# Splitting the channel-norm normalise step over ScalarE, VectorE and GpSimd

A Trainium2 kernel in raw Bass, reviewed for correctness before it was run.

## The reference

~~~python
import numpy as np
import jax
import jax.numpy as jnp
def _softmax(x, axis=-1):
    return jax.nn.softmax(x, axis=axis)
def _gelu(x):
    return jax.nn.gelu(x, approximate=True)
def _silu(x):
    return jax.nn.silu(x)
def _sigmoid(x):
    return jax.nn.sigmoid(x)
def _layernorm(x, axis=-1, eps=1e-5):
    m = jnp.mean(x, axis=axis, keepdims=True)
    v = jnp.var(x, axis=axis, keepdims=True)
    return (x - m) / jnp.sqrt(v + eps)
def _scatter_add(tgt, idx, src, axis=0):
    return tgt.at[idx].add(src)
def _segment_sum(src, seg, n):
    return jax.ops.segment_sum(src, seg, n)
kernel_name = 'mk_metaformer_d1_conv_nhwc96_1182cf'
def setup_inputs(seed: int = 0):
    np.random.seed(seed)
    _w = jnp.asarray
    def _rec_inputs():
        import jax
        import jax.numpy as jnp
        _gk = jax.random.key(seed)
        x = 0.0001108 + 1 * jax.random.normal(jax.random.fold_in(_gk, 1), (32, 112, 112, 96), jnp.float32)
        return x
    x = _rec_inputs()
    def _L0_conv_setup():
        import jax, jax.numpy as jnp
        import numpy as np
        CH = 96
        key = jax.random.key(seed)
        x = jax.random.normal(key, (32, 112, 112, CH), dtype=jnp.float32)
        base = jnp.array([[1.0, 0.0, -1.0], [0.0, 1.0, 0.0], [-1.0, 0.0, 1.0]], dtype=jnp.float32)
        kernel = jnp.tile(base[:, :, None, None], (1, 1, 1, CH))
        return {'x': x, 'kernel': kernel}
    _L0_conv_all = _L0_conv_setup()
    _L0_conv_in = {k: v for k, v in _L0_conv_all.items() if k in ('kernel', )}
    del _L0_conv_all
    def _L0_ffn_setup():
        import jax, jax.numpy as jnp
        import numpy as np
        def _float_quantize(x, exp_bits, man_bits):
            bias = 2 ** (exp_bits - 1) - 1
            _, e = jnp.frexp(x)
            e = e - 1
            e = jnp.maximum(e, 1 - bias)
            scale = jnp.exp2((e - man_bits).astype(x.dtype))
            q = jnp.round(x / scale) * scale
            max_val = jnp.asarray((2.0 - 2.0 ** (-man_bits)) * 2.0 ** bias, x.dtype)
            q = jnp.where(jnp.abs(q) > max_val, jnp.sign(q) * jnp.inf, q)
            return jnp.where(x == 0, jnp.zeros_like(x), q)
        EXP_MUL, MAN_MUL = (5, 2)
        EXP_ACC, MAN_ACC = (5, 10)
        q_mul = lambda x: _float_quantize(x, EXP_MUL, MAN_MUL)
        q_acc = lambda x: _float_quantize(x, EXP_ACC, MAN_ACC)
        def _qlinear(x, W, b):
            y = q_acc(jnp.einsum('bsk,nk->bsn', q_mul(x), q_mul(W)))
            return q_acc(y + q_mul(b))
        key = jax.random.key(seed)
        ks = jax.random.split(key, 5)
        n_embd, hidden = (96, 4 * 96)
        B, S = (16, 4096)
        s_in = 1.0 / np.sqrt(n_embd)
        s_h = 1.0 / np.sqrt(hidden)
        return {'x': jax.random.normal(ks[0], (B, S, n_embd), jnp.float32), 'W1': jax.random.normal(ks[1], (hidden, n_embd), jnp.float32) * s_in, 'b1': jax.random.normal(ks[2], (hidden,), jnp.float32) * s_in, 'W2': jax.random.normal(ks[3], (n_embd, hidden), jnp.float32) * s_h, 'b2': jax.random.normal(ks[4], (n_embd,), jnp.float32) * s_h}
    _L0_ffn_all = _L0_ffn_setup()
    _L0_ffn_in = {k: v for k, v in _L0_ffn_all.items() if k in ('W1', 'b1', 'W2', 'b2', )}
    del _L0_ffn_all
    return {
        "x": x,
        "L0_conv_kernel": _L0_conv_in["kernel"],
        "L0_ffn_W1": _L0_ffn_in["W1"],
        "L0_ffn_b1": _L0_ffn_in["b1"],
        "L0_ffn_W2": _L0_ffn_in["W2"],
        "L0_ffn_b2": _L0_ffn_in["b2"],
    }
def reference(x, L0_conv_kernel, L0_ffn_W1, L0_ffn_b1, L0_ffn_W2, L0_ffn_b2):
    import jax
    import jax.numpy as jnp
    def _L0_conv_ref(x, kernel):
        import jax, jax.numpy as jnp
        import numpy as np
        CH = 96
        y = jax.lax.conv_general_dilated(x, kernel, window_strides=(1, 1), padding='SAME', dimension_numbers=('NHWC', 'HWIO', 'NHWC'), feature_group_count=CH)
        return y + x
    def _L0_ffn_ref(x, W1, b1, W2, b2):
        import jax, jax.numpy as jnp
        import numpy as np
        def _float_quantize(x, exp_bits, man_bits):
            bias = 2 ** (exp_bits - 1) - 1
            _, e = jnp.frexp(x)
            e = e - 1
            e = jnp.maximum(e, 1 - bias)
            scale = jnp.exp2((e - man_bits).astype(x.dtype))
            q = jnp.round(x / scale) * scale
            max_val = jnp.asarray((2.0 - 2.0 ** (-man_bits)) * 2.0 ** bias, x.dtype)
            q = jnp.where(jnp.abs(q) > max_val, jnp.sign(q) * jnp.inf, q)
            return jnp.where(x == 0, jnp.zeros_like(x), q)
        EXP_MUL, MAN_MUL = (5, 2)
        EXP_ACC, MAN_ACC = (5, 10)
        q_mul = lambda x: _float_quantize(x, EXP_MUL, MAN_MUL)
        q_acc = lambda x: _float_quantize(x, EXP_ACC, MAN_ACC)
        def _qlinear(x, W, b):
            y = q_acc(jnp.einsum('bsk,nk->bsn', q_mul(x), q_mul(W)))
            return q_acc(y + q_mul(b))
        h = jax.nn.relu(_qlinear(x, W1, b1))
        y = _qlinear(h, W2, b2)
        return y
    def _gn(v, G=32, eps=1e-5):
        B_, H_, W_, C_ = v.shape
        g = v.reshape(B_, H_, W_, G, C_ // G)
        m = jnp.mean(g, axis=(1, 2, 4), keepdims=True)
        s = jnp.var(g, axis=(1, 2, 4), keepdims=True)
        return ((g - m) / jnp.sqrt(s + eps)).reshape(v.shape)
    def _ln_c(v, eps=1e-6):
        m = jnp.mean(v, axis=-1, keepdims=True)
        s = jnp.var(v, axis=-1, keepdims=True)
        return (v - m) / jnp.sqrt(s + eps)
    def _ln_t(v, eps=1e-5):
        m = jnp.mean(v, axis=-1, keepdims=True)
        s = jnp.var(v, axis=-1, keepdims=True)
        return (v - m) / jnp.sqrt(s + eps)
    def _to_tokens(v):
        B_, H_, W_, C_ = v.shape
        return v.reshape(B_, H_ * W_, C_)
    def _from_tokens(t, like):
        return t.reshape(like.shape)
    x = x + _L0_conv_ref(_ln_c(x), L0_conv_kernel)
    t = _to_tokens(x)
    t = t + _L0_ffn_ref(_ln_t(t), L0_ffn_W1, L0_ffn_b1, L0_ffn_W2, L0_ffn_b2)
    x = _from_tokens(t, x)
    return x
_drawn_inputs = setup_inputs
def setup_inputs(seed=0):
    import zlib
    import numpy as np
    out = dict(_drawn_inputs(seed))
    spreads = {}
    factors = {'L0_ffn_b2': 4.08}
    for name, (base, spread) in spreads.items():
        noise = np.random.default_rng([zlib.crc32(name.encode()), seed]).standard_normal(out[name].shape)
        drawn = base * np.exp(spread * noise) if base else spread * noise
        out[name] = jnp.asarray(drawn.astype(out[name].dtype))
    for name, factor in factors.items():
        out[name] = (out[name] * factor).astype(out[name].dtype)
    return out
~~~

## The kernel before

This version passed the check below.

~~~python
from contextlib import ExitStack
import concourse.bass as bass
from concourse import mybir
F32 = mybir.dt.float32
F16 = mybir.dt.float16
BF16 = mybir.dt.bfloat16
F8 = mybir.dt.float8e5
I16 = mybir.dt.int16
U16 = mybir.dt.uint16
ALU = mybir.AluOpType
ACT = mybir.ActivationFunctionType
DY = 3
DX = 3
PAIR = 2
CG = 1
TAPS = PAIR * DX
IMGS = 2
CW = 8
HALF = CW // 2
BAND_RING = 3
NORM_RING = 2
FFN_RING = 7
ACT_COLS = 6
EPS_C = 1e-6
EPS_T = 1e-5
ROUND8 = 2.0 ** 31
def metaformer(nc, x, conv_kernel, w1, b1, w2, b2, bands, out):
    B, H, W, C = x.shape
    HID = w1.shape[0]
    P = 128
    J = HID // P
    CHUNKS = W // CW
    UNIT = IMGS * CHUNKS
    GROUPS = C // PAIR
    NB = C * DX
    TOK = CW * H
    assert W % CW == 0 and C % PAIR == 0 and HID % P == 0 and HALF * H <= 512 and PAIR * IMGS * W <= 512
    assert B % IMGS == 0 and 2 * GROUPS % BAND_RING == 0
    assert 2 * UNIT % NORM_RING == 0 and 2 * UNIT % FFN_RING == 0
    with ExitStack() as ctx:
        def sb(name, shape, dt):
            return ctx.enter_context(nc.sbuf_tensor(name, shape, dt))
        def ps(name, shape, dt=F32):
            return ctx.enter_context(nc.psum_tensor(name, shape, dt))
        def sem(name):
            return ctx.enter_context(nc.semaphore(name))
        images = sb("images", [H, 2, IMGS, C, W], F32)
        xf = sb("xf", [P, FFN_RING, CW, C], F32)
        xn = sb("xn", [H, NORM_RING, CW, C], F32)
        band_ring = sb("band_ring", [H, BAND_RING, TAPS, H], F32)
        hid = sb("hid", [P, 2, J * TOK + P - H], F16)
        xt = sb("xt", [P, 2, TOK // 2], U16)
        xq = sb("xq", [H, 2, HALF, P], BF16)
        y = sb("y", [H, 2, CW, C], F16)
        w1t = sb("w1t", [C, HID], F16)
        w2t = sb("w2t", [P, J, C], F16)
        b1q = sb("b1q", [P, J], F32)
        b2q = sb("b2q", [H, C], F16)
        ident = sb("ident", [P, P], BF16)
        stats = sb("stats", [H, 2, 2, CW, 3], F32)
        std = sb("std", [H, 2, 2, CW], F32)
        rstd = sb("rstd", [H, 2, CW], F32)
        neg_mean = sb("neg_mean", [H, 2, CW], F32)
        eps = sb("eps", [H, 2], F32)
        conv_ps = ps("conv_ps", [P, 2, 512])
        hid_ps = ps("hid_ps", [P, 2, 2, 512])
        xt_ps = ps("xt_ps", [P, 1024], BF16)
        y_ps = ps("y_ps", [P, 512])
        rstd_t = xt_ps[0:H, 512:512 + 2 * CW].bitcast(F32)
        xq_8 = xq[:, :, :, :].bitcast(F8).rearrange("p b v (c o) -> p b v c o", o=2)
        xt_8 = xt[:, :, :].bitcast(F8).rearrange("p b (v h o) -> p b v o h", v=HALF, o=2)
        STAGED_FROM = UNIT
        QUARTERS = 4
        QGROUPS = GROUPS // QUARTERS
        QB = NB // QUARTERS
        band_stage = images[:, 1, :, :, :].rearrange("p i c w -> p (i c w)")[:, 0:2 * QB * H] \
            .rearrange("p (s g n h) -> p s g n h", s=2, g=QGROUPS, h=H)
        xf_flat = xf[:, :, :, :].rearrange("p r w c -> p (r w c)")
        free = [0]
        def staged(parts, n):
            a = xf_flat[0:parts, free[0]:free[0] + n]
            free[0] += n
            assert free[0] <= FFN_RING * CW * C
            return a
        ones = staged(H, 2 * H)
        PARTS = 3
        part_rows = [slice(32 * k, 32 * k + DY) for k in range(PARTS)]
        KP = 32 * (PARTS - 1) + DY
        shift = staged(KP, H).bitcast(BF16)
        is_centre = staged(KP, 1)
        taps_in = staged(KP, NB)
        taps = staged(KP, NB)
        part = staged(KP, NB).bitcast(BF16)[:, 0:NB]
        taps_16 = staged(KP, NB).bitcast(BF16)[:, 0:NB]
        w1f = staged(P, J * C).rearrange("p (j c) -> p j c", j=J)
        w2f = staged(C, HID)
        w_16 = staged(P, HID).bitcast(BF16)[:, 0:HID]
        w_8 = staged(P, HID).bitcast(F8)[:, 0:HID]
        b1_in = staged(P, J)
        b1_8 = staged(P, J).bitcast(F8)[:, 0:J]
        b2_in = staged(H, C)
        b2_8 = staged(H, C).bitcast(F8)[:, 0:C]
        SETUP_COLS = 4
        SETUPS = H // SETUP_COLS
        STEP_SETUPS = 5
        band_ps = [bank[0:H, 0:SETUP_COLS * QB] for bank in
                   (conv_ps[:, 0], conv_ps[:, 1], y_ps, *(hid_ps[:, k, u] for k in range(2) for u in range(2)))]
        BANKS = len(band_ps)
        w1_in, w2_in, small_in, taps_sem = sem("w1_in"), sem("w2_in"), sem("small_in"), sem("taps_in")
        consts = sem("consts")
        prep = sem("prep")
        w_mm, w_copied = sem("w_mm"), sem("w_copied")
        band_mm = sem("band_mm")
        band_col = [sem("band_col_dve"), sem("band_col_act")]
        bands_out = [sem(f"bands_out{i}") for i in range(QUARTERS)]
        xn_in = [sem(f"xn_in{i}") for i in range(NORM_RING)]
        xf_in = [sem(f"xf_in{i}") for i in range(FFN_RING)]
        x_out = [sem(f"x_out{i}") for i in range(FFN_RING)]
        band_in = [sem(f"band_in{i}") for i in range(BAND_RING)]
        conv_mm, conv_saved, with_conv = sem("conv_mm"), sem("conv_saved"), sem("with_conv")
        stats_t_done, std_t_done, rstd_t_done = sem("stats_t_done"), sem("std_t_done"), sem("rstd_t_done")
        stats_c_done, std_c_done, rstd_c_done = sem("stats_c_done"), sem("std_c_done"), sem("rstd_c_done")
        neg_done = sem("neg_done")
        normed = [sem("normed_act"), sem("normed_dve")]
        xq_done, xt_mm, xt_copied = sem("xq_done"), sem("xt_mm"), sem("xt_copied")
        hid_mm, hid_cast, hid_biased, hid_quant = sem("hid_mm"), sem("hid_cast"), sem("hid_biased"), sem("hid_quant")
        y_mm, y_cast, y_biased, summed = sem("y_mm"), sem("y_cast"), sem("y_biased"), sem("summed")
        LOOP = 2 * UNIT
        CONV_AT = -UNIT - 1
        NORM_AT = -LOOP - 2
        LOOP_AT = 5
        TOTAL = B * CHUNKS
        LAST = max(0, (TOTAL - LOOP - 4 - LOOP_AT) // LOOP)
        END = TOTAL + 3
        def ffn_in(t):
            return 0 <= t < TOTAL
        def norm_in(t):
            return 0 <= t + LOOP < TOTAL
        def conv_channels(t):
            m, k = divmod(t - CONV_AT, UNIT)
            return range(C * k // UNIT, C * (k + 1) // UNIT) if 0 <= m < B // IMGS else range(0)
        def saved_in(t, lo, hi):
            return [ch // PAIR for ch in conv_channels(t)[lo:hi] if ch % PAIR == PAIR - 1]
        def wait(eng, s, n):
            if not (isinstance(n, int) and n <= 0):
                eng.wait_ge(s, n)
        def chunk_at(e):
            k = e % CHUNKS
            return (e // UNIT) % 2, e // CHUNKS % IMGS, slice(CW * k, CW * k + CW)
        def dma_count(r, e, ring, per=LOOP):
            return (per // ring) * 16 * r + 16 * (e // ring + 1)
        def setups(c, t):
            n = STEP_SETUPS * (t - NORM_AT)
            return range(n, min(n + STEP_SETUPS, QUARTERS * SETUPS)) if c == t and n >= 0 else range(0)
        def run(eng, step):
            for c in range(NORM_AT - 1, LOOP_AT):
                step(0, c, c)
            if LAST:
                with eng.Fori(0, LAST) as r:
                    for c in range(LOOP_AT, LOOP_AT + LOOP):
                        step(r, c, c)
            for c in range(LOOP_AT, END - LOOP * LAST):
                step(LAST, c, LOOP * LAST + c)
        with nc.Block() as block:
            @block.gpsimd
            def _(pool):
                for i, v in enumerate((EPS_T, EPS_C)):
                    op = pool.memset(eps[:, i:i + 1], v)
                op.then_inc(consts, 1)
                pool.memset(ones, 1.0).then_inc(consts, 1)
                pool.memset(ident[:, :], 1.0).then_inc(consts, 1)
                pool.memset(shift, 0.0).then_inc(consts, 1)
                pool.memset(taps_16, 0.0).then_inc(consts, 1)
                pool.wait_ge(consts, 5)
                for k, rows in enumerate(part_rows):
                    if k:
                        pool.wait_ge(consts, 5 + 2 * k)
                    pool.affine_select(out=shift[rows, :], in_=ones[rows, :], pattern=[[1, 2 * H]],
                                       compare_op=ALU.is_equal, fill=0.0, base=-(H - 2),
                                       channel_multiplier=-1).then_inc(consts, 1)
                    pool.affine_select(out=is_centre[rows, :], in_=ones[rows, 0:1], pattern=[[1, 1]],
                                       compare_op=ALU.is_equal, fill=0.0, base=1,
                                       channel_multiplier=-1).then_inc(consts, 1)
                pool.wait_ge(consts, 11)
                pool.affine_select(out=ident[:, :], in_=ident[:, :], pattern=[[1, P]], compare_op=ALU.is_equal,
                                   fill=0.0, base=0, channel_multiplier=-1).then_inc(consts, 1)
                pool.memset(xq[:, :, :, C:P], 0.0).then_inc(consts, 1)
                pool.memset(hid[:, :, J * TOK:], 0.0).then_inc(consts, 1)
                def add_conv(r, e):
                    b, i, cols = chunk_at(e)
                    if e % UNIT == 0:
                        wait(pool, conv_saved, GROUPS * (2 * r + e // UNIT + 1))
                    pool.wait_ge(xf_in[e % FFN_RING], dma_count(r, e, FFN_RING))
                    x2 = xf[0:H, e % FFN_RING]
                    pool.tensor_tensor(x2, x2, images[:, b, i, :, cols].rearrange("p c w -> p w c"), ALU.add).then_inc(with_conv, 1)
                def add_ffn(r, e):
                    wait(pool, y_biased, LOOP * r + e + 1)
                    res = xf[0:H, e % FFN_RING]
                    pool.tensor_tensor(res, res, y[:, e % 2], ALU.add).then_inc(summed, CW)
                def step(r, c, t):
                    if ffn_in(t - 3):
                        add_ffn(r, c - 3)
                    if ffn_in(t + 2):
                        add_conv(r, c + 2)
                run(pool, step)
            @block.sync
            def _(sp):
                for rows in part_rows:
                    sp.dma_start(taps_in[rows, :].rearrange("p (d c) -> p d c", d=DX),
                                 conv_kernel.rearrange("y x i c -> y x (i c)")).then_inc(taps_sem, 16)
                sp.dma_start(w1f, w1.rearrange("(j p) c -> p j c", p=P)).then_inc(w1_in, 16)
                with nc.allow_non_contiguous_dma(reason="384 biases, once"):
                    sp.dma_start(b1_in[:, :], b1.rearrange("(j p) -> p j", p=P)).then_inc(small_in, 16)
                sp.dma_start(b2_in, b2.rearrange("(a c) -> a c", a=1).broadcast_to([H, C])).then_inc(small_in, 16)
                sp.dma_start(w2f, w2).then_inc(w2_in, 16)
                def chunk_of(dram, r, e):
                    n, cols = e // CHUNKS, chunk_at(e)[2]
                    if isinstance(r, int):
                        return dram[2 * IMGS * r + n, :, cols, :]
                    return dram[bass.ds(2 * IMGS * r + n, 1), :, cols, :].rearrange("b h w c -> (b h) w c")
                def load_xf(r, e):
                    sp.dma_start(xf[0:H, e % FFN_RING], chunk_of(x, r, e)).then_inc(xf_in[e % FFN_RING], 16)
                def store(r, e):
                    wait(sp, summed, CW * (LOOP * r + e + 1))
                    sp.dma_start(chunk_of(out, r, e), xf[0:H, e % FFN_RING]).then_inc(x_out[e % FFN_RING], 16)
                def load_xn(r, n):
                    for s in normed:
                        wait(sp, s, LOOP * r + n - NORM_RING + 1)
                    sp.dma_start(xn[:, n % NORM_RING], chunk_of(x, r, n)).then_inc(xn_in[n % NORM_RING], 16)
                def load_bands(r, c, t):
                    for ch in conv_channels(t):
                        if ch % PAIR == 0:
                            n = GROUPS * ((c - CONV_AT) // UNIT) + ch // PAIR
                            wait(sp, conv_mm, 2 * GROUPS * r + n - BAND_RING + 1)
                            sp.dma_start(band_ring[:, n % BAND_RING], bands[ch // PAIR]) \
                                .then_inc(band_in[n % BAND_RING], 16)
                def step(r, c, t):
                    if ffn_in(t + 3):
                        wait(sp, x_out[(c + 3) % FFN_RING], dma_count(r, c + 3 - FFN_RING, FFN_RING))
                    if ffn_in(t - 3):
                        store(r, c - 3)
                    if ffn_in(t + 3):
                        load_xf(r, c + 3)
                    if norm_in(t + 3):
                        load_xn(r, c + 3 + LOOP)
                    if t + 2 == CONV_AT:
                        for s in bands_out:
                            sp.wait_ge(s, 16)
                    load_bands(r, c + 2, t + 2)
                run(sp, step)
                for i in range(FFN_RING):
                    sp.wait_ge(x_out[i], dma_count(0, TOTAL - 1 - (TOTAL - 1 - i) % FFN_RING, FFN_RING))
            @block.tensor
            def _(pe):
                pe.wait_ge(consts, 14)
                pe.wait_ge(prep, 2)
                for j in range(J):
                    mm = pe.matmul(hid_ps[0:C, 0, 0, P * j:P * j + P], w_16[:, C * j:C * j + C], ident[:, :],
                                   start=True, stop=True)
                mm.then_inc(w_mm, 1)
                pe.wait_ge(prep, 4)
                for j in range(J):
                    mm = pe.matmul(hid_ps[:, 1, 0, C * j:C * j + C], w_16[0:C, P * j:P * j + P], ident[0:C, 0:C],
                                   start=True, stop=True)
                mm.then_inc(w_mm, 1)
                pe.wait_ge(prep, 31)
                pe.wait_ge(w_copied, 2)
                def build(n):
                    q, i = divmod(n, SETUPS)
                    if n >= BANKS:
                        pe.wait_ge(band_col[(n - BANKS) % 2], (n - BANKS) // 2 + 1)
                    for a in range(SETUP_COLS):
                        h = SETUP_COLS * i + a
                        mm = pe.matmul(band_ps[n % BANKS][:, QB * a:QB * (a + 1)], shift[:, H - 1 - h:2 * H - 1 - h],
                                       taps_16[:, QB * q:QB * (q + 1)], start=True, stop=True)
                    mm.then_inc(band_mm, 1)
                def to_channels(r, e):
                    wait(pe, xq_done, LOOP * r + e + 1)
                    wait(pe, xt_copied, LOOP * r + e)
                    for v in range(HALF):
                        mm = pe.matmul(xt_ps[:, H * v:H * v + H], xq[:, e % 2, v, :], ident[0:H, 0:H],
                                       start=True, stop=True, is_transpose=True)
                    mm.then_inc(xt_mm, 1)
                def ffn1_may_start(r, e):
                    wait(pe, xt_copied, LOOP * r + e + 1)
                    wait(pe, hid_cast, J * (LOOP * r + e))
                def ffn1_may_end(r, e):
                    wait(pe, hid_cast, J * (LOOP * r + e) + J - 2)
                def ffn1(r, e, j):
                    k = (J * e + j) % 2
                    for u in range(2):
                        mm = pe.matmul(hid_ps[:, k, u, 0:HALF * H], w1t[:, P * j:P * j + P],
                                       xt_8[0:C, e % 2, HALF // 2 * u:HALF // 2 * (u + 1)], start=True, stop=True)
                    mm.then_inc(hid_mm, 1)
                def ffn2(r, e, u, at_last=None):
                    n = 2 * (LOOP * r + e) + u
                    if u == 0:
                        wait(pe, hid_quant, LOOP * r + e + 1)
                    wait(pe, y_cast, n)
                    for w in range(HALF):
                        tok = (HALF * u + w) * H
                        for j in range(J):
                            if w == HALF - 1 and j == J - 1 and at_last:
                                at_last()
                            mm = pe.matmul(y_ps[:, C * w:C * w + C], hid[:, e % 2, TOK * j + tok:TOK * j + tok + P],
                                           w2t[:, j, :], start=(j == 0), stop=(j == J - 1))
                    mm.then_inc(y_mm, 1)
                def conv(r, c, t, ch, at_last=None):
                    m = (c - CONV_AT) // UNIT
                    g, i = divmod(ch, PAIR)
                    n = GROUPS * m + g
                    if i == 0:
                        if g == 0:
                            if t == CONV_AT:
                                for s in band_col:
                                    pe.wait_ge(s, QUARTERS * SETUPS // 2)
                            for s in normed:
                                wait(pe, s, LOOP * r + UNIT * (m + 1))
                        wait(pe, conv_saved, 2 * GROUPS * r + n - 1)
                        pe.wait_ge(band_in[n % BAND_RING], dma_count(r, n, BAND_RING, 2 * GROUPS))
                    dst = conv_ps[0:H, n % 2, IMGS * W * i:IMGS * W * (i + 1)].rearrange("p (m w) -> p m w", m=IMGS)
                    for dx in (1, 0, 2):
                        if dx == 2 and at_last:
                            at_last()
                        lo, hi = max(0, 1 - dx), min(W, W + 1 - dx)
                        mm = pe.matmul(dst[:, :, lo:hi], band_ring[:, n % BAND_RING, PAIR * dx + i, :],
                                       images[:, m % 2, :, ch, lo + dx - 1:hi + dx - 1], start=(dx == 1),
                                       stop=(dx == 2), skip_group_check=True)
                    if i == PAIR - 1:
                        mm.then_inc(conv_mm, 1)
                def convs(r, c, t, lo, hi, at_last=None):
                    chans = conv_channels(t)[lo:hi]
                    for ch in chans:
                        conv(r, c, t, ch, at_last if ch == chans[-1] else None)
                    if at_last and not len(chans):
                        at_last()
                def step(r, c, t):
                    for n in setups(c, t):
                        build(n)
                    if ffn_in(t - 1):
                        to_channels(r, c - 1)
                    convs(r, c, t, 1, 3, (lambda: ffn1_may_start(r, c - 1)) if ffn_in(t - 1) else None)
                    if ffn_in(t - 1):
                        ffn1(r, c - 1, 0)
                    convs(r, c, t, 3, C)
                    if ffn_in(t - 2):
                        ffn2(r, c - 2, 0, (lambda: ffn1_may_end(r, c - 1)) if ffn_in(t - 1) else None)
                    elif ffn_in(t - 1):
                        ffn1_may_end(r, c - 1)
                    if ffn_in(t - 1):
                        ffn1(r, c - 1, 1)
                        ffn1(r, c - 1, 2)
                    convs(r, c + 1, t + 1, 0, 1)
                    if ffn_in(t - 2):
                        ffn2(r, c - 2, 1)
                run(pe, step)
            @block.scalar
            def _(act):
                act.wait_ge(w_mm, 1)
                nc.scalar.activation(w1t[:, :], hid_ps[0:C, 0, 0, 0:HID], ACT.Identity).then_inc(w_copied, 1)
                act.wait_ge(w_mm, 2)
                nc.scalar.activation(w2t[:, :, :], hid_ps[:, 1, 0, 0:J * C].rearrange("p (j c) -> p j c", j=J),
                                     ACT.Identity).then_inc(w_copied, 1)
                def build(n):
                    q, i = divmod(n, SETUPS)
                    act.wait_ge(band_mm, n + 1)
                    if q >= 2 and i == 1:
                        act.wait_ge(bands_out[q - 2], 16)
                    nc.scalar.activation(band_stage[:, q % 2, :, :, SETUP_COLS * i:SETUP_COLS * (i + 1)],
                                         band_ps[n % BANKS].rearrange("p (h g n) -> p g n h", h=SETUP_COLS, n=TAPS),
                                         ACT.Identity).then_inc(band_col[1], 1)
                def send(q):
                    for s in band_col:
                        act.wait_ge(s, SETUPS // 2 * (q + 1))
                    act.dma_start(bands[QGROUPS * q:QGROUPS * (q + 1)].rearrange("g h n k -> h g n k"),
                                  band_stage[:, q % 2]).then_inc(bands_out[q], 16)
                def copy_xt(r, e):
                    wait(act, xt_mm, LOOP * r + e + 1)
                    nc.scalar.activation(xt[:, e % 2], xt_ps[:, 0:TOK // 2].bitcast(U16),
                                         ACT.Identity).then_inc(xt_copied, 1)
                def cast_hid(r, e, j):
                    k = (J * e + j) % 2
                    wait(act, hid_mm, J * (LOOP * r + e) + j + 1)
                    if j == 0:
                        wait(act, y_mm, 2 * (LOOP * r + e) - 2)
                    nc.scalar.activation(hid[:, e % 2, TOK * j:TOK * (j + 1)].rearrange("p (u n) -> p u n", u=2),
                                         hid_ps[:, k, :, 0:HALF * H], ACT.Identity).then_inc(hid_cast, 1)
                def cast_y(r, e, u):
                    n = 2 * (LOOP * r + e) + u
                    wait(act, y_mm, n + 1)
                    if u == 0:
                        wait(act, summed, CW * (LOOP * r + e - 1))
                    nc.scalar.activation(y[:, e % 2, HALF * u:HALF * u + HALF, :],
                                         y_ps[0:H, 0:HALF * C].rearrange("p (w c) -> p w c", c=C),
                                         ACT.Identity).then_inc(y_cast, 1)
                def normalise(r, n, lo, hi):
                    b, i, cols = chunk_at(n)
                    if lo == 0:
                        wait(act, neg_done, LOOP * r + n + 1)
                        wait(act, with_conv, LOOP * r + n - LOOP + 1)
                        if n == STAGED_FROM:
                            for s in bands_out:
                                act.wait_ge(s, 16)
                    for w in range(lo, hi):
                        op = nc.scalar.activation(images[:, b, i, :, cols.start + w], xn[:, n % NORM_RING, w, :],
                                                  ACT.Identity, bias=neg_mean[:, n % 2, w:w + 1],
                                                  scale=rstd[:, n % 2, w:w + 1])
                    if hi == ACT_COLS:
                        op.then_inc(normed[0], 1)
                def save_conv(r, c, t, lo, hi):
                    m = (c - CONV_AT) // UNIT
                    for g in saved_in(t, lo, hi):
                        n = GROUPS * m + g
                        wait(act, conv_mm, 2 * GROUPS * r + n + 1)
                        nc.scalar.activation(
                            images[:, m % 2, :, PAIR * g:PAIR * (g + 1), :].rearrange("p i c w -> p c i w"),
                            conv_ps[0:H, n % 2, 0:PAIR * IMGS * W].rearrange("p (c i w) -> p c i w", c=PAIR,
                                                                             i=IMGS),
                            ACT.Identity).then_inc(conv_saved, 1)
                def root_t(r, e):
                    wait(act, stats_t_done, LOOP * r + e + 1)
                    nc.scalar.activation(std[:, e % 2, 0, :], stats[:, e % 2, 0, :, 2], ACT.Sqrt,
                                         bias=eps[:, 0:1], scale=1.0 / C).then_inc(std_t_done, 1)
                def root_c(r, n):
                    wait(act, stats_c_done, LOOP * r + n + 1)
                    nc.scalar.activation(std[:, n % 2, 1, :], stats[:, n % 2, 1, :, 2], ACT.Sqrt,
                                         bias=eps[:, 1:2], scale=1.0 / C).then_inc(std_c_done, 1)
                def step(r, c, t):
                    for n in setups(c, t):
                        if n % 2:
                            build(n)
                        if n % SETUPS == SETUPS - 1:
                            send(n // SETUPS)
                    if ffn_in(t - 3):
                        cast_y(r, c - 3, 1)
                    if ffn_in(t - 1):
                        copy_xt(r, c - 1)
                    if norm_in(t + 1):
                        normalise(r, c + 1 + LOOP, 0, ACT_COLS // 2)
                    save_conv(r, c, t, 0, 1)
                    if norm_in(t + 1):
                        normalise(r, c + 1 + LOOP, ACT_COLS // 2, ACT_COLS)
                    if ffn_in(t - 1):
                        cast_hid(r, c - 1, 0)
                    save_conv(r, c, t, 1, 2)
                    save_conv(r, c, t, 3, C)
                    if ffn_in(t + 1):
                        root_t(r, c + 1)
                    save_conv(r, c, t, 2, 3)
                    if ffn_in(t - 2):
                        cast_y(r, c - 2, 0)
                    if norm_in(t + 2):
                        root_c(r, c + 2 + LOOP)
                    if ffn_in(t - 1):
                        cast_hid(r, c - 1, 1)
                        cast_hid(r, c - 1, 2)
                run(act, step)
            @block.vector
            def _(dve):
                dve.wait_ge(w1_in, 16)
                dve.tensor_copy(w_8[:, 0:J * C], w1f.rearrange("p j c -> p (j c)"),
                                saturate=False).then_inc(prep, 1)
                dve.wait_ge(prep, 1)
                dve.tensor_copy(w_16[:, 0:J * C], w_8[:, 0:J * C]).then_inc(prep, 1)
                dve.wait_ge(w_mm, 1)
                dve.wait_ge(w2_in, 16)
                dve.tensor_copy(w_8[0:C, :], w2f, saturate=False).then_inc(prep, 1)
                dve.wait_ge(prep, 3)
                dve.tensor_copy(w_16[0:C, :], w_8[0:C, :]).then_inc(prep, 1)
                dve.wait_ge(taps_sem, 16 * PARTS)
                dve.wait_ge(consts, 14)
                for rows in part_rows:
                    tv = taps[rows, :].rearrange("p (g d i) -> p d g i", d=DX, i=PAIR)
                    ti = taps_in[rows, :].rearrange("p (d g i) -> p d g i", d=DX, i=PAIR)
                    lo = GROUPS // 2
                    for d in range(DX):
                        for half in range(2):
                            gs = slice(lo * half, lo * (half + 1))
                            if d == 1:
                                op = dve.tensor_scalar(tv[:, d, gs], ti[:, d, gs], is_centre[rows, :], None, ALU.add)
                            else:
                                op = dve.tensor_copy(tv[:, d, gs], ti[:, d, gs])
                            op.then_inc(prep, 1)
                steps = 4 + 2 * DX * PARTS
                for k in range(PARTS):
                    dve.wait_ge(prep, steps)
                    for rows in part_rows[k:]:
                        dst = taps_16 if rows is part_rows[k] else part
                        dve.tensor_copy(dst[rows, :], taps[rows, :]).then_inc(prep, 1)
                        steps += 1
                    dve.wait_ge(prep, steps)
                    for rows in part_rows[k + 1:]:
                        dve.tensor_tensor(taps[rows, :], taps[rows, :], part[rows, :], ALU.subtract).then_inc(prep, 1)
                        steps += 1
                dve.wait_ge(small_in, 32)
                dve.tensor_copy(b1_8[:, :], b1_in[:, :], saturate=False).then_inc(prep, 1)
                dve.tensor_copy(b2_8, b2_in, saturate=False).then_inc(prep, 1)
                dve.wait_ge(prep, 33)
                dve.tensor_copy(b1q[:, :], b1_8[:, :]).then_inc(prep, 1)
                dve.tensor_copy(b2q[:, :], b2_8).then_inc(prep, 1)
                def build(n):
                    q, i = divmod(n, SETUPS)
                    dve.wait_ge(band_mm, n + 1)
                    if q >= 2 and i == 0:
                        dve.wait_ge(bands_out[q - 2], 16)
                    dve.tensor_copy(band_stage[:, q % 2, :, :, SETUP_COLS * i:SETUP_COLS * (i + 1)],
                                    band_ps[n % BANKS].rearrange("p (h g n) -> p g n h", h=SETUP_COLS, n=TAPS)) \
                        .then_inc(band_col[0], 1)
                def add_bias(r, e, j):
                    wait(dve, hid_cast, J * (LOOP * r + e) + j + 1)
                    part_j = hid[:, e % 2, TOK * j:TOK * (j + 1)]
                    dve.tensor_scalar(part_j, part_j, b1q[:, j:j + 1], None, ALU.add).then_inc(hid_biased, 1)
                def quantise(r, e):
                    wait(dve, hid_biased, J * (LOOP * r + e) + J)
                    bits = hid[:, e % 2, 0:J * TOK]
                    dve.tensor_scalar(bits.bitcast(U16), bits.bitcast(I16), ROUND8, -ROUND8, ALU.add,
                                      ALU.add).then_inc(hid_quant, 1)
                def moments(i, e, src):
                    for w in range(0, CW, 2):
                        op = dve.bn_stats(stats[:, e % 2, i, w:w + 2, :].rearrange("p w s -> p (w s)"),
                                          src[:, w:w + 2, :].rearrange("p w c -> p c w"))
                    return op
                def statistics_t(r, e):
                    wait(dve, with_conv, LOOP * r + e + 1)
                    wait(dve, xq_done, LOOP * r + e - 1)
                    moments(0, e, xf[0:H, e % FFN_RING]).then_inc(stats_t_done, 1)
                def statistics_c(r, n):
                    for s in normed:
                        wait(dve, s, LOOP * r + n - 1)
                    dve.wait_ge(xn_in[n % NORM_RING], dma_count(r, n, NORM_RING))
                    moments(1, n, xn[:, n % NORM_RING]).then_inc(stats_c_done, 1)
                def add_y_bias(r, e):
                    wait(dve, y_cast, 2 * (LOOP * r + e) + 2)
                    dve.tensor_tensor(y[:, e % 2], y[:, e % 2], b2q[:, :].unsqueeze(1).broadcast_to([H, CW, C]),
                                      ALU.add).then_inc(y_biased, 1)
                def invert_t(r, e):
                    wait(dve, xt_copied, LOOP * r + e)
                    wait(dve, std_t_done, LOOP * r + e + 1)
                    dve.reciprocal(rstd_t, std[:, e % 2, 0]).then_inc(rstd_t_done, 1)
                def invert_c(r, n):
                    wait(dve, std_c_done, LOOP * r + n + 1)
                    dve.reciprocal(rstd[:, n % 2], std[:, n % 2, 1]).then_inc(rstd_c_done, 1)
                def negate_mean(r, n):
                    wait(dve, rstd_c_done, LOOP * r + n + 1)
                    dve.scalar_tensor_tensor(out=neg_mean[:, n % 2, :], in0=stats[:, n % 2, 1, :, 1], scalar=-1.0,
                                             in1=rstd[:, n % 2], op0=ALU.mult, op1=ALU.mult).then_inc(neg_done, 1)
                def scale(r, e):
                    for w in range(CW):
                        op = dve.scalar_tensor_tensor(
                            out=xq_8[:, e % 2, w // 2, 0:C, w % 2], in0=xf[0:H, e % FFN_RING, w, :],
                            scalar=stats[:, e % 2, 0, w, 1:2], in1=rstd_t[:, w:w + 1].broadcast_to([H, C]),
                            op0=ALU.subtract, op1=ALU.mult, saturate=False)
                    op.then_inc(xq_done, 1)
                def normalise(r, n):
                    b, i, cols = chunk_at(n)
                    wait(dve, with_conv, LOOP * r + n - LOOP + 1)
                    if n == STAGED_FROM:
                        for s in bands_out:
                            dve.wait_ge(s, 16)
                    for w in range(ACT_COLS, CW):
                        op = dve.tensor_scalar(images[:, b, i, :, cols.start + w], xn[:, n % NORM_RING, w, :],
                                               stats[:, n % 2, 1, w, 1:2], rstd[:, n % 2, w:w + 1],
                                               ALU.subtract, ALU.mult)
                    op.then_inc(normed[1], 1)
                def step(r, c, t):
                    if norm_in(t + 1):
                        invert_c(r, c + 1 + LOOP)
                    if ffn_in(t - 2):
                        add_bias(r, c - 2, 0)
                    if norm_in(t + 1):
                        negate_mean(r, c + 1 + LOOP)
                        normalise(r, c + 1 + LOOP)
                    if ffn_in(t - 2):
                        add_bias(r, c - 2, 1)
                        add_bias(r, c - 2, 2)
                    if ffn_in(t - 3):
                        add_y_bias(r, c - 3)
                    if ffn_in(t - 2):
                        quantise(r, c - 2)
                    if ffn_in(t):
                        invert_t(r, c)
                    if ffn_in(t + 1):
                        statistics_t(r, c + 1)
                    if ffn_in(t):
                        wait(dve, rstd_t_done, LOOP * r + c + 1)
                    if norm_in(t + 2):
                        statistics_c(r, c + 2 + LOOP)
                    for n in setups(c, t):
                        if n % 2 == 0:
                            build(n)
                    if ffn_in(t):
                        scale(r, c)
                run(dve, step)
_INS = ["x", "L0_conv_kernel", "L0_ffn_W1", "L0_ffn_b1", "L0_ffn_W2", "L0_ffn_b2"]
def kernel(**inputs):
    import numpy as np
    import concourse.bacc as bacc
    from concourse.bass_utils import run_bass_kernel_spmd
    nc = bacc.Bacc("TRN2", target_bir_lowering=False, num_devices=1,
                   dynamic_dma_scratch_size=1024)
    arrays, args = {}, []
    for name in _INS:
        a = np.ascontiguousarray(inputs[name])
        arrays[f"in_{name}"] = a
        args.append(nc.dram_tensor(f"in_{name}", a.shape, mybir.dt.from_np(a.dtype), kind="ExternalInput").ap())
    H, C = inputs["x"].shape[1], inputs["x"].shape[3]
    bands = nc.dram_tensor("bands", (C // CG // 2, H, TAPS * CG, H), F32, kind="Internal").ap()
    out = nc.dram_tensor("out", inputs["x"].shape, F32, kind="ExternalOutput").ap()
    metaformer(nc, *args, bands, out)
    r = run_bass_kernel_spmd(nc, [arrays], core_ids=[0])
    return r.results[0]["out"]
~~~

## The change

The channel layer norm writes eight image columns per chunk: ScalarE takes six and VectorE took the other two. This version keeps one column on VectorE and gives the last to GpSimd, with a new constant `DVE_COLS` and a third semaphore, `normed_pool`, in `normed`. GpSimd runs the same subtract-and-multiply from `xn`, `stats` and `rstd` after its two residual adds in each step. The aim is to shorten VectorE's share of the step.

~~~diff
--- before.py
+++ after.py
@@ -20,8 +20,9 @@
 BAND_RING = 3
 NORM_RING = 2
 FFN_RING = 7
 ACT_COLS = 6
+DVE_COLS = 1
 EPS_C = 1e-6
 EPS_T = 1e-5
 ROUND8 = 2.0 ** 31
 def metaformer(nc, x, conv_kernel, w1, b1, w2, b2, bands, out):
@@ -120,9 +121,9 @@
         conv_mm, conv_saved, with_conv = sem("conv_mm"), sem("conv_saved"), sem("with_conv")
         stats_t_done, std_t_done, rstd_t_done = sem("stats_t_done"), sem("std_t_done"), sem("rstd_t_done")
         stats_c_done, std_c_done, rstd_c_done = sem("stats_c_done"), sem("std_c_done"), sem("rstd_c_done")
         neg_done = sem("neg_done")
-        normed = [sem("normed_act"), sem("normed_dve")]
+        normed = [sem("normed_act"), sem("normed_dve"), sem("normed_pool")]
         xq_done, xt_mm, xt_copied = sem("xq_done"), sem("xt_mm"), sem("xt_copied")
         hid_mm, hid_cast, hid_biased, hid_quant = sem("hid_mm"), sem("hid_cast"), sem("hid_biased"), sem("hid_quant")
         y_mm, y_cast, y_biased, summed = sem("y_mm"), sem("y_cast"), sem("y_biased"), sem("summed")
         LOOP = 2 * UNIT
@@ -196,13 +197,26 @@
                 def add_ffn(r, e):
                     wait(pool, y_biased, LOOP * r + e + 1)
                     res = xf[0:H, e % FFN_RING]
                     pool.tensor_tensor(res, res, y[:, e % 2], ALU.add).then_inc(summed, CW)
+                def normalise(r, n):
+                    b, i, cols = chunk_at(n)
+                    wait(pool, rstd_c_done, LOOP * r + n + 1)
+                    if n == STAGED_FROM:
+                        for s in bands_out:
+                            pool.wait_ge(s, 16)
+                    for w in range(ACT_COLS + DVE_COLS, CW):
+                        op = pool.tensor_scalar(images[:, b, i, :, cols.start + w], xn[:, n % NORM_RING, w, :],
+                                                stats[:, n % 2, 1, w, 1:2], rstd[:, n % 2, w:w + 1],
+                                                ALU.subtract, ALU.mult)
+                    op.then_inc(normed[2], 1)
                 def step(r, c, t):
                     if ffn_in(t - 3):
                         add_ffn(r, c - 3)
                     if ffn_in(t + 2):
                         add_conv(r, c + 2)
+                    if norm_in(t + 1):
+                        normalise(r, c + 1 + LOOP)
                 run(pool, step)
             @block.sync
             def _(sp):
                 for rows in part_rows:
@@ -556,9 +570,9 @@
                     wait(dve, with_conv, LOOP * r + n - LOOP + 1)
                     if n == STAGED_FROM:
                         for s in bands_out:
                             dve.wait_ge(s, 16)
-                    for w in range(ACT_COLS, CW):
+                    for w in range(ACT_COLS, ACT_COLS + DVE_COLS):
                         op = dve.tensor_scalar(images[:, b, i, :, cols.start + w], xn[:, n % NORM_RING, w, :],
                                                stats[:, n % 2, 1, w, 1:2], rstd[:, n % 2, w:w + 1],
                                                ALU.subtract, ALU.mult)
                     op.then_inc(normed[1], 1)
~~~

## The check

The check is the build for the chip, then a run in the instruction-level simulator with its race detector on. The run must end, and the outputs must be finite and agree with the reference within bounds. The ways it can end:

A. it passes
B. a data race: two accesses to the same memory (SBUF, PSUM or DRAM) that nothing orders, a PSUM bank conflict among them
C. a semaphore race: a wait that different increments can meet, or an increment or clear that is not ordered with a wait and can change what the wait sees
D. deadlock or hang: instructions wait on each other for ever, whether the build finds the cycle, the simulator stops, or the run times out
E. NaN or inf turns up in an output or on the way
F. wrong values: finite, but they differ from the reference by more than the check allows
G. a read of memory that was never written or still holds another tile's data, or an access out of bounds
H. the build refuses the kernel: no space, an operand or instruction that the hardware rules do not allow, or a check of the builder such as low-precision accumulation
I. the chip stops the program with an error

## The review, before the run

Sizes: CHUNKS = 14, UNIT = 28, LOOP = 56, TOTAL = 448, LAST = 6. In step c the new Pool `normalise` handles n = c+57.

**Coverage.** ScalarE writes w = 0..5, VectorE `range(6, 7)`, and Pool `range(7, 8)`. Each column is written once, and `op` is bound in every loop.

**Inputs.** Pool waits `rstd_c_done >= LOOP*r+n+1`. That reciprocal follows `std_c_done`, which follows `stats_c_done`, which follows `xn_in`. So `rstd`, `stats[..., 1:2]` and `xn` are all complete. No `neg_done` wait is needed, because Pool does not read `neg_mean`.

**Reuse of inputs.** `load_xn`, `statistics_c` and the PE `conv` all loop `for s in normed`, so they pick up the third semaphore. `statistics_c(n+2)` waits for n+1 increments, which means Pool's n is done. `invert_c(n+2)` follows it through `root_c`. `load_xn(n+2)` waits for the same count.

**Counts.** Pool increments `normed[2]` once per chunk, 448 in all, under the same `norm_in(t + 1)` condition as the other two engines. Only Pool increments it. The PE needs 28(m+1), and Pool reaches that at step 28m-30, the PE step in which channel 0 of unit m is issued.

**Deadlock.** At that step Pool first runs `add_conv(c+2)` with e a multiple of 28, so it waits for `conv_saved` of unit m-1. Those matmuls are the PE's `convs(r, c, t, 1, 3)` and `(3, C)`, issued before `convs(r, c + 1, t + 1, 0, 1)`. ScalarE's saves do not wait on Pool's step c. The VectorE waits in step c reach only Pool's step c-1. SP's `load_xn(c+3+LOOP)` waits on Pool's step c, which needs the `xf` load from SP's step c-1. No cycle appears.

**Staging alias.** `band_stage` lies in `images[:, 1]`. Pool waits on all `bands_out` at n = 28. That n occurs only at c = -29, outside the dynamic loop.

**Overwrite of `images`.** This deserves the least trust. ScalarE and VectorE wait `with_conv >= n-LOOP+1` before overwriting chunk n-56; Pool does not. The old occupant's PE reads and ScalarE saves are covered, because Pool waited `conv_saved` for that unit in `add_conv`.

What remains is Pool's own read in `add_conv(c+1)`, one step earlier. From c = 3 on, `add_ffn(c-3)` waits `y_biased`. VectorE gives that increment after its own `normalise(c+1+LOOP)` has waited `with_conv >= c+2`, so a semaphore chain exists.

For c = -1..2 (n = 56..59) `add_ffn` does not run, and `rstd_c_done` shows at most `with_conv >= c+1`. There only Pool's program order separates the read from the write.

Both instructions cover partitions 0..111, so each Q7 core rereads and rewrites only its own 16 partitions. The Trainium skill's "GPSIMD Engine Reference" says a core starts the next instruction after finishing its share of the previous one. Its stale-data case is a read of another core's write; this is a same-core read followed by a write. Other Pool instructions also stand between the two. The hardware order is sound; the residual risk is a detector that demands a semaphore even here.

**Cross-engine writes to `images`.** The three engines write different columns, interleaved at element granularity. ScalarE and VectorE already did this.

**Legality.** Operands are fp32 in SBUF with `[H, 1]` pointer scalars of one dtype, and none is in PSUM. About 58 semaphores are declared, below the 256 on the core, of which some are reserved.

**Numerics.** The arithmetic is the same `(x - mean) * rstd` in fp32, with VectorE's operands and order. All columns are written before the conv reads them.

Chances: A 0.64, B 0.25, C 0.02, D 0.03, E 0.01, F 0.01, G 0.01, H 0.02, I 0.01.

Forecast: A.

## The result

The version failed with a data race.

~~~text
RaceCondition: Single-core race (core 0)
WRITE(images) without proper synchronization with prior op READ(images) which is Pool instruction #76, but this WRITE is only synchronized with Pool instructions through #75.
Prior Instruction I-187 :  PL TensorTensor wait:S[xf_in0]>=16 out=[dt.float32@xf_set:[[5376, 112], [1, 768]]] in=[dt.float32@xf_set:[[5376, 112], [1, 768]], dt.float32@images_set:[[43008, 112], [1, 8], [112, 96]]] op=AluOpType.add  update:S[with_conv]++1
Current Instruction I-193 :  PL TensorScalarPtr wait:S[rstd_c_done]>=57 out=[dt.float32@images_set+7:[[43008, 112], [112, 96]]] in=[dt.float32@xn_set+672:[[1536, 112], [1, 96]], dt.float32@stats_set+46:[[96, 112], [1, 1]], dt.float32@rstd_set+7:[[16, 112], [1, 1]]] op0=AluOpType.subtract reverse0=False op1=AluOpType.mult reverse1=False apply_transpose=False is_tensor_scalar_addr=False is_scalar_tensor_tensor=False is_tensor_tensor_scan=False negate_second_output=False  update:S[normed_pool]++1
~~~

## The repair

A later version passed the same check. Against the failing version:

~~~diff
--- before.py
+++ after.py
@@ -200,7 +200,8 @@
                     pool.tensor_tensor(res, res, y[:, e % 2], ALU.add).then_inc(summed, CW)
                 def normalise(r, n):
                     b, i, cols = chunk_at(n)
-                    wait(pool, rstd_c_done, LOOP * r + n + 1)
+                    if n < LOOP:
+                        pool.wait_ge(rstd_c_done, n + 1)
                     if n == STAGED_FROM:
                         for s in bands_out:
                             pool.wait_ge(s, 16)
@@ -212,6 +213,9 @@
                 def step(r, c, t):
                     if ffn_in(t - 3):
                         add_ffn(r, c - 3)
+                    if norm_in(t + 1) and c + 1 >= 0:
+                        wait(pool, rstd_c_done, LOOP * r + c + 2 + LOOP)
+                        wait(pool, with_conv, LOOP * r + c + 2)
                     if ffn_in(t + 2):
                         add_conv(r, c + 2)
                     if norm_in(t + 1):
@@ -249,14 +253,14 @@
                             sp.dma_start(band_ring[:, n % BAND_RING], bands[ch // PAIR]) \
                                 .then_inc(band_in[n % BAND_RING], 16)
                 def step(r, c, t):
+                    if norm_in(t + 3):
+                        load_xn(r, c + 3 + LOOP)
                     if ffn_in(t + 3):
                         wait(sp, x_out[(c + 3) % FFN_RING], dma_count(r, c + 3 - FFN_RING, FFN_RING))
                     if ffn_in(t - 3):
                         store(r, c - 3)
                     if ffn_in(t + 3):
                         load_xf(r, c + 3)
-                    if norm_in(t + 3):
-                        load_xn(r, c + 3 + LOOP)
                     if t + 2 == CONV_AT:
                         for s in bands_out:
                             sp.wait_ge(s, 16)
~~~

## Which parts matter

Each of these was run through the same check:

- only the part of the repair at lines 203 to 203 (from `wait(pool, rstd_c_done, LOOP * r + n + 1)`) of the failing version: failed with a data race ("RaceCondition: Single-core race (core 0) / READ(stats) without proper synchronization with prior op WRITE(stats) which is DVE instruction #487, but this READ is only synchronized with DVE instructions through #482. / Prior Instruction I-22251 : DVE BNStats out=[dt.float32@stats_set+42:[[96, 112], [1, 6]]] in=[dt.float32@xn_set+576:[[1536, 112], [1, 96], [96, 2]]]  update:S[stats_c_done]++1")
- only the part of the repair at lines 215 to 215 (from `if ffn_in(t + 2):`) of the failing version: passed the check
- only the part of the repair at lines 252 to 252 (from `if ffn_in(t + 3):`) of the failing version: failed with a data race ("RaceCondition: Single-core race (core 0) / WRITE(xn) without proper synchronization with prior op WRITE(xn) that updates xn_in0 to 16, but this WRITE only waited on xn_in0 >= 0. Both are SDMA packets (numbered per (queue, engine) ring, over the whole run, in the order their producers registered them): prior is packets on HWDGE queue of SP (qSPDynamicHW) engines 0,1,2,3,4,5,6,7,8,9,10,11,12,13,14,15 (#7 on engine 0); current is packets on HWDGE queue of SP (qSPDynamicHW) engines 0,1,2,3,4,5,6,7,8,9,10,11,12,13,14,15 (#8 on engine 0): same ring (engine 0),")
- only the part of the repair at lines 258 to 259 (from `if norm_in(t + 3):`) of the failing version: deadlocked ("DeadlockException: Deadlock detected! / simulate(): machine quiescent with 76 timeline(s) still parked — deadlock: /   core 0 I-1361: parked on SemWait { wait: SyncWait { sync_type: semaphore, id: 111, ant_name: Some("bands_out0"), wait_mode: sem_ge_imm, wait_value: Some(16), wait_reg: None }, receive_overhead_ns: 0 }")

## Why

**The pair of accesses.** The current instruction waits `S[rstd_c_done]>=57` and writes `images_set+7`. Pool's new `wait(pool, rstd_c_done, LOOP * r + n + 1)` gives 57 at r = 0, n = 56. Since `normalise(r, c + 1 + LOOP)` has LOOP = 56, this is step c = -1.

The prior instruction waits `S[xf_in0]>=16` and reads `images_set` from offset 0. That is `add_conv(0)`, called as `add_conv(r, c + 2)` in step c = -2. `chunk_at(0)` and `chunk_at(56)` name the same buffer half, image and columns. The read covers columns 0..7 and the write hits column 7, so the write overwrites data that the read uses.

**What orders them.** ScalarE and VectorE both hold `with_conv >= LOOP * r + n - LOOP + 1` before overwriting chunk n-56. Pool's `normalise` leaves it out and waits only on `rstd_c_done`.

That count does not reach the read. `invert_c(56)` is the first thing VectorE does in step -1, ahead of its own `with_conv >= 1` wait in `normalise(56)`. In step -2, VectorE's `normalise(55)` asks for `with_conv >= 0`, which `wait` drops.

The last Pool work the chain proves complete comes from `statistics_c(56)`. It waits each `normed` semaphore for 55, so it covers Pool's `normalise(54)`. That instruction comes just before `add_conv(0)`. This agrees with "only synchronized with Pool instructions through #75" against a read at #76. Whether #75 is that instruction or a separate wait instruction after it is not settled.

After that only Pool's program order stands between read and write, and the detector does not accept it.

By reading, the same gap exists for n = 57, 58 and 59. From c = 3 on, `add_ffn(c-3)` waits `y_biased`, which VectorE increments after its own `with_conv >= c+2` wait. The tool reported only n = 56.

**The repair.** The insertion before `if ffn_in(t + 2):` is the cure; alone it passed the check. Its `wait(pool, with_conv, LOOP * r + c + 2)` equals n-LOOP+1, the count the other two engines use. At c = -1 it is 1, the completion of `add_conv(0)`. It cannot block on Pool's later work, since those c+2 increments were issued in earlier steps. It is a real wait on the reader's completion, so it orders the pair rather than hiding it.

The `rstd_c_done` wait beside it repeats a value that `normalise` still waited for in that run. By the chain above it shows only `with_conv >= c+1`. Keeping only the `with_conv` line should be enough (not run).

The change at line 203 removes the in-place `rstd_c_done` wait for n >= LOOP, because the insertion now makes it. Alone it failed on READ(stats). It belongs to moving that wait and is not part of the cure.

The two SP edits move `load_xn` to the front of the step and are not needed to cure this race. One half alone issues the load twice and races on `xn`; the other half alone drops it and deadlocks. Why the load was moved is not settled by the runs.

## On a chip

Probably only the checker objects. Read and write both cover partitions 0..111, and the Trainium skill's "GPSIMD Engine Reference" says each Q7 core serves its own 16 partitions of every instruction and starts the next after finishing its share; its measured stale case needs a different core's write. That page reports no measurement of a same-core write after a read, and no chip run is shown.

## The review in hindsight

The review found the fault and forecast the wrong letter. It wrote: "For c = -1..2 (n = 56..59) `add_ffn` does not run, and `rstd_c_done` shows at most `with_conv >= c+1`. There only Pool's program order separates the read from the write." That is the reported race, down to the first chunk.

The risk it underrated came next: "The hardware order is sound; the residual risk is a detector that demands a semaphore even here." The check is the simulator with its race detector, so the detector's rule decides, and the review took it as likelier, without giving evidence, that it would accept program order on one engine.

The passing kernel gave evidence against that. In `statistics_t`, VectorE has `wait(dve, xq_done, LOOP * r + e - 1)` before `bn_stats` overwrites `stats`. The earlier reader is VectorE's own `scale`, and `xq_done` is VectorE's own semaphore. `statistics_c` does the same with `normed_dve`. These are writes after reads on one engine, each guarded by that engine's own completion count.

With an unguarded same-engine pair worked out to the step, B deserved more than 0.25. The rest of the tracing, including the chain from c = 3 on, agrees with the code; the run reported only n = 56 and does not test that chain.

## What to carry to other kernels

When work is moved to another engine, account for every wait of the code it is copied from, including waits on semaphores that the new engine itself increments, and check that such a wait counts only work that engine issued earlier. This race detector does not take program order on Pool as ordering a later write after an earlier read of the same bytes; a wait whose semaphore chain reaches the reader's completion, or an explicit drain, must stand between them. Check the first trips separately: a chain that exists only through another routine's wait is missing while that routine is still off.
